# A change to a kernel

A Trainium2 kernel in raw Bass. Each change is traced through the code before it is run; then its result is given, and at the end why.

## The inputs

From the reference program:

~~~python
kernel_name = 'mk_adj_ffn_d2_adj_r2_b4b8c9'
~~~

The reference program's inputs, by name, type and shape:

~~~text
x: float32 [4096, 256]
adj: float32 [4096, 4096]
L0_gnn_W: float32 [256, 256]
L0_gnn_b: float32 [256]
L0_ffn_Wg: float32 [256, 8]
L0_ffn_bg: float32 [8]
L0_ffn_W1: float32 [8, 256, 1024]
L0_ffn_b1: float32 [8, 1024]
L0_ffn_W2: float32 [8, 1024, 256]
L0_ffn_b2: float32 [8, 256]
L1_gnn_W: float32 [256, 256]
L1_gnn_b: float32 [256]
~~~

## The kernel

This version passes the check below. Parts that the changes do not touch are left out, as marked.

~~~python
import concourse.bass as bass
from concourse import mybir
P = 128
T = 4096
NT = T // P
D = 256
DC = D // P
F = 1024
FC = F // P
E = 8
G = 8
NG = NT // G
SWEEP = 1024
NS = T // SWEEP
OT = SWEEP // P
JU = 4
NJG = NT // JU
SLOT = 256
# ... lines 19 to 21 left out
BLOCKS = 2 * MAX_PAIRS * SR
WS = 64.0
YS = 256.0
EPS = 1e-5
F32 = mybir.dt.float32
F16 = mybir.dt.float16
I32 = mybir.dt.int32
U8 = mybir.dt.uint8
# ... lines 30 to 32 left out
ds = bass.ds
UNITS = 2 * E * DC
W2_UNIT0 = E * DC
STAGES = 4
class Steps:
    def __init__(self, eng, sem, base=0):
        self.eng, self.sem, self.base, self.n = eng, sem, base, 0
    def did(self, ins):
        ins.then_inc(self.sem, 1)
        self.n += 1
    def wait(self):
        self.eng.wait_ge(self.sem, self.base + self.n)
    def link(self, ins):
        self.did(ins)
        self.wait()
def program(nc, x, adjT, W0, b0, Wg, bg, W1, b1t, W2, b2, WL, bL, identity, upper, out):
    adj8 = nc.dram_tensor("adj8", [NS, P, NT, SWEEP], U8, kind="Internal").ap()
    ln_rows = nc.dram_tensor("ln_rows", [T + P, 2 * D], F16, kind="Internal").ap()
    x_rows = nc.dram_tensor("x_rows", [T + P, D], F32, kind="Internal").ap()
    end = nc.sbuf_usable_end - 32
    bottom = -(-nc.sbuf_base // 64) * 64
    X_AT = (end - NT * D * 4) // 64 * 64
    W_AT = X_AT + NT * D * 4 - UNITS * 2 * 1024 * 2
    size = {F32: 4, F16: 2, I32: 4, U8: 1}
    class Region:
        def __init__(self, at, top):
            self.at, self.top = at, top
        def __call__(self, name, shape, dt):
            n = size[dt]
            for k in shape[1:]:
                n *= k
            t = nc.alloc_sbuf_tensor_at(name, shape, dt, offset=self.at)
            self.at += -(-n // 64) * 64
            assert self.at <= self.top, (name, self.at, self.top)
            return t
    keep = Region(bottom, W_AT)
    ident = keep("ident", [P, P], F32)
    ident16 = keep("ident16", [P, P], F16)
    before = keep("before", [P, P], F32)
    ones = keep("ones", [P, P], F32)
    zeros16 = keep("zeros16", [P, P], F16)
    b0_all = keep("b0_all", [P, D], F32)
    bL_all = keep("bL_all", [P, D], F32)
    bg_all = keep("bg_all", [P, E], F32)
    w0s = keep("w0s", [P, 2, DC, D], F16)
# ... lines 78 to 84 stand in the diff
    ve = keep("ve", [P, G], F32)
    std = keep("std", [P, G], F32)
    rstd = keep("rstd", [P, G], F32)
    nt1 = keep("nt1", [P, G], F32)
    nt2 = keep("nt2", [P, G], F32)
    degp = keep("degp", [P, NS, NT], F32)
    rdeg = keep("rdeg", [P, NT], F32)
    dinv = keep("dinv", [P, NT], F32)
    tokens = keep("tokens", [P, BLOCKS + 2 * SR], I32)
    gates = keep("gates", [P, BLOCKS], F32)
    table = keep("table", [P, 64], I32)
    xn = keep("xn", [P, 2, D], F32)
    WORK_AT = keep.at
# ... lines 98 to 106 stand in the diff
        if name not in sems:
            sems[name] = nc.alloc_semaphore(name)
        return sems[name]
    def norm_stats(v, st, tile, tag, turn):
        st.did(v.memset(carry[:, 0:1], 0.0))
        for b in range(G):
            st.did(v.bn_stats(stats[:, b, :], tile(b)))
        st.wait()
# ... lines 115 to 117 left out
        st.wait()
        v.tensor_scalar(ve[:, :], mv[:, :, 1], EPS, None, ALU.add).then_inc(sem(tag + "var_ready"), 1)
# ... lines 120 to 126 left out
    NORM_STEPS = 2 * G + 8
    V_NORM3 = NORM_STEPS + G + 28
    def norm_root(a, tag, turn):
        a.wait_ge(sem(tag + "var_ready"), turn + 1)
        a.activation(std[:, :], ve[:, :], ACT.Sqrt).then_inc(sem(tag + "std_ready"), 1)
    def transpose_tile(pe, src, dst):
        for c in range(DC):
            last = pe.transpose(dst[:, c * P:(c + 1) * P], src[:, c * P:(c + 1) * P], ident[:, :])
        return last
    def product(pe, dst, hi, lo, w):
        k = 0
        for c in range(DC):
            for left, right in ((hi, 0), (lo, 0), (hi, 1)):
# ... lines 140 to 157 stand in the diff
              (wg_sb[:, :, :], Wg.rearrange("(c p) n -> p c n", p=P)),
# ... lines 159 to 192 stand in the diff
            v.sem_inc(sem("adj_h_ready"), JU)
# ... lines 194 to 293 stand in the diff
            pe.sem_inc(sem("xT_ps_ready"), 2)
            pe.sem_inc(sem("hid_ps_ready"), 2)
# ... lines 296 to 337 stand in the diff
    second = w("second", [P, NT, E], F32)
    both = w("both", [P, NT, E], F32)
    rev = w("rev", [P, E], F32)
# ... lines 341 to 348 left out
    cnt = w("cnt", [P, NT], F32)
# ... lines 350 to 358 left out
    spare_i = w("spare_i", [P, 1], I32)
    spare = w("spare", [P, 1], F32)
# ... lines 361 to 367 stand in the diff
        return ap.unsqueeze(1).broadcast_to([P, NT, E])
    def over_experts(ap):
        return ap.unsqueeze(2).broadcast_to([P, NT, E])
# ... lines 371 to 380 stand in the diff
                            dst = dst.rearrange("p (f d) -> p f d", d=D)
                            src = src.rearrange("a p f d -> p (a f) d")
                        else:
                            src = src.rearrange("a p f -> p (a f)")
                        sp.dma_start(dst, src).then_inc(sem(f"unit_loaded{b}"), 16)
            for g in range(NG):
                mine_v = lambda rows: rows[g * G * P:(g + 1) * G * P, :].rearrange("(n p) d -> p n d", p=P)
                sp.wait_ge(sem("gn_ready"), 2 + (g + 1) * G)
# ... lines 389 to 419 stand in the diff
            st.link(v.tensor_tensor(col[3][:, :], dinv[:, :], dinv[:, :], ALU.mult))
            st.link(v.tensor_tensor(col[2][:, :], col[3][:, :], col[1][:, :], ALU.mult))
            st.link(v.tensor_scalar(col[3][:, :], col[2][:, :], -0.5, 1.5, ALU.mult, ALU.add))
# ... lines 423 to 425 left out
            per = NORM_STEPS
            with v.Fori(0, NG) as g:
                n = g * G
                st = Steps(v, sem("v_norm1"), g * per)
                v.wait_ge(sem("x1_ready"), n + G)
# ... lines 431 to 438 left out
                                        mv[:, k, 0:1], rstd[:, k:k + 1], ALU.subtract, ALU.mult).then_inc(sem("gn_ready"), 1)
# ... lines 440 to 504 left out
            with v.Fori(0, NT // 2) as h:
                for i in range(4):
# ... lines 507 to 510 left out
                    for k, factor in enumerate((number, wt[i % 2])):
                        last = v.tensor_scalar(blk_hot[i][:, k, :], count[:, 0:BLOCKS], blk[:, i % 2, ds(n, 1)],
                                               factor[:, ds(n, 1)], ALU.is_equal, ALU.mult)
                    last.then_inc(sem("blk_hot_ready"), 1)
# ... lines 515 to 523 left out
            st.did(v.tensor_copy(gates[:, :], pb[5][:, BLOCKS:2 * BLOCKS]))
            st.link(v.tensor_scalar(lack[:, :], pb[5][:, 0:BLOCKS], 0.0, spare[:, 0:1], ALU.is_equal, ALU.mult))
            st.link(v.tensor_tensor(lack[:, :], pb[5][:, 0:BLOCKS], lack[:, :], ALU.add))
# ... lines 527 to 539 stand in the diff
            a.sem_inc(sem("gT_ready"), 2)
            a.wait_ge(sem("cnt_ready"), 1)
            a.activation(col[2][:, :], col[1][:, :], ACT.Sqrt).then_inc(sem("cnt_root"), 1)
# ... lines 543 to 549 stand in the diff
                if g + 1 < NG:
                    means(g + 1)
                norm_root(a, "n1_", g)
                for k in range(G + 1):
                    if k < G:
                        a.wait_ge(sem("gn_ready"), n + k + 1 + 2)
                        a.copy(rows16[:, n + k, 0:D], xn[:, k % 2, :]).then_inc(sem("rows_hi_ready"), 1)
                    if k >= 1:
# ... lines 558 to 560 left out
                        a.copy(gT[:, q % 2, :], pb[q % 2][:, 0:D]).then_inc(sem("gT_ready"), 1)
# ... lines 562 to 575 stand in the diff
            pe.sem_inc(sem("gates_used"), 2)
            with pe.Fori(0, NG) as g:
                n = g * G
                for k in range(G + 1):
                    if k < G:
                        pe.wait_ge(sem("gn_ready"), n + k + 1 + 2)
                        pe.wait_ge(sem("gT_ready"), n + k + 1)
                        transpose_tile(pe, xn[:, k % 2, :], pb[k % 2]).then_inc(sem("gT_ps_ready"), 1)
                    if k >= 1:
                        q = k - 1
                        pe.wait_ge(sem("gT_ready"), n + q + 1 + 2)
                        for c in range(DC):
                            last = pe.matmul(pb[2][:, ds((n + q) * E, E)], gT[:, q % 2, c * P:(c + 1) * P], wg_sb[:, c, :],
# ... lines 589 to 599 left out
            with pe.Fori(0, NT // 2) as h:
                for i in range(4):
# ... lines 602 to 604 left out
                    pe.matmul(pb[5][:, 0:2 * BLOCKS], row_hot[i][:, :], blk_hot[i][:, :, :].rearrange("p k a -> p (k a)"),
                              start=False, stop=False, skip_group_check=True).then_inc(sem("inverse_used"), 1)
# ... lines 607 to 610 left out
    act_h = [w(f"act_h{i}", [P, 2, FC, SLOT], F16) for i in range(2)]
    y = [w(f"y{i}", [P, SR, D], F32) for i in range(2)]
    FQ = FC // 2
# ... lines 614 to 621 stand in the diff
            pool.sem_inc(sem("token_ready"), 1)
            pairs = pool.value_load(table[0:1, PAIRS_AT:PAIRS_AT + 1], min_val=1, max_val=MAX_PAIRS)
            def gather(s, i):
                pool.tensor_copy(token[i][:, :], tokens[:, ds(s * SR, SR)]).then_inc(sem("token_ready"), 1)
                pool.wait_ge(sem("token_ready"), s + 2)
                pool.sem_inc(sem("waited"), 1)
# ... lines 628 to 642 left out
                    pool.sem_inc(sem("waited"), 1)
# ... lines 644 to 647 left out
                        pool.sem_inc(sem("waited"), 1)
# ... lines 649 to 653 left out
        def _(pe):
# ... lines 655 to 657 left out
            def transposes(i):
                dst = pb[i][:, :].bitcast(F16).rearrange("p (h c n) -> p h c n", h=2, c=DC)
                for h in range(2):
                    for c in range(DC):
                        for r in range(SR):
                            last = pe.transpose(dst[:, h, c, r * P:(r + 1) * P],
                                                rows[i][:, r, h * D + c * P:h * D + (c + 1) * P], ident16[:, :])
                last.then_inc(sem("rT_ps_ready"), 1)
            pe.wait_ge(sem("rows_loaded0"), 16 * SR)
            transposes(0)
            with pe.Fori(0, pairs) as pr:
                for i in range(2):
# ... lines 670 to 672 left out
                    for q in range(FQ):
                        pe.wait_ge(sem("act_f_ready"), s * FQ + q + 1)
                        for k in range(2):
                            f = 2 * q + k
                            m = 0
# ... lines 678 to 684 stand in the diff
                    pe.wait_ge(sem(f"rows_loaded{1 - i}"), (pr + i) * (16 * SR) + 16 * SR)
# ... lines 686 to 688 left out
                    for q in range(FQ):
                        pe.wait_ge(sem("act_h_ready"), s * FQ + q + 1 + FQ)
                        for k in range(2):
                            f = 2 * q + k
                            for ah, wh in ((0, 0), (0, 1), (1, 0)):
                                for r in range(SR):
                                    last = pe.matmul(pb[6 + r][:, 0:D], act_h[i][:, ah, f, r * P:(r + 1) * P],
# ... lines 696 to 700 left out
        def _(a):
            a.sem_inc(sem("act_f_ready"), FQ)
            pairs = a.value_load(table[0:1, PAIRS_AT:PAIRS_AT + 1], min_val=1, max_val=MAX_PAIRS)
            with a.Fori(0, pairs) as pr:
                for i in range(2):
                    s = pr * 2 + i
                    e = a.value_load(table[0:1, ds(s, 1)], min_val=0, max_val=E - 1)
                    for q in range(FQ):
                        a.wait_ge(sem("act_ps_ready"), s * FQ + q + 1)
                        a.wait_ge(sem("act_h_ready"), s * FQ + q + 1)
                        for k in range(2):
                            last = a.activation(act_f[q][:, k, :], pb[2 + q][:, k * SLOT:(k + 1) * SLOT], ACT.Gelu,
                                                bias=b1_sb[:, ds(e * FC + (2 * q + k), 1)], scale=1.0 / WS)
                        last.then_inc(sem("act_f_ready"), 1)
        @block.vector
        def _(v):
            v.sem_inc(sem("rT_ready"), 1)
            v.sem_inc(sem("act_h_ready"), FQ)
            v.sem_inc(sem("y_taken"), 2)
            v.sem_inc(sem("y_scaled"), SR)
            pairs = v.value_load(table[0:1, PAIRS_AT:PAIRS_AT + 1], min_val=1, max_val=MAX_PAIRS)
# ... lines 722 to 727 stand in the diff
                for i in range(2):
                    s = pr * 2 + i
                    e = v.value_load(table[0:1, ds(s, 1)], min_val=0, max_val=E - 1)
                    v.wait_ge(sem("y_ps_ready"), s + 1)
                    for q in range(FQ):
                        v.wait_ge(sem("act_f_ready"), s * FQ + q + 1 + FQ)
                        hi = act_h[i][:, 0, 2 * q:2 * q + 2, :]
                        v.tensor_copy(hi, act_f[q][:, :, :]).then_inc(sem("act_hi_ready"), 1)
                        v.wait_ge(sem("act_hi_ready"), s * FQ + q + 1)
# ... lines 737 to 742 left out
                    for r in range(SR):
                        last = v.scalar_tensor_tensor(out=y_f[:, r, :], in0=pb[6 + r][:, 0:D], scalar=1.0 / WS,
# ... lines 745 to 755 left out
    AFTER_FEAT = w.at
    scale = nc.alloc_sbuf_tensor_at("scale", [P, G], F32, offset=AFTER_FEAT)
# ... lines 758 to 761 left out
        def _(sp):
            for g in range(NG):
                sp.dma_start(x_sb[:, g * G:(g + 1) * G, :], x_rows[g * G * P:(g + 1) * G * P, :].rearrange("(n p) d -> p n d", p=P)
                             ).then_inc(sem("x2_loaded"), 16)
                sp.wait_ge(sem("x2_loaded"), g * 16 + 16)
# ... lines 767 to 791 left out
        def _(a):
            a.sem_inc(sem("own_ready"), 2)
            with a.Fori(0, NG) as g:
                n = g * G
                norm_root(a, "n2_", g)
                for k in range(G):
                    a.wait_ge(sem("scaled_ready"), n + k + 1)
                    a.mul(feat[:, ds(n + k, 1), 0, :].rearrange("p a d -> p (a d)"), shift_f[:, k % 2, :], YS
                          ).then_inc(sem("feat_hi_ready"), 1)
                    a.activation(own[:, ds(n + k, 1), :].rearrange("p a d -> p (a d)"), shift_f[:, k % 2, :], ACT.Copy,
                                 scale=dinv[:, ds(n + k, 1)]).then_inc(sem("own_ready"), 1)
# ... lines 803 to 834 left out
    mine = lambda s: pb[4 * (s % 2):4 * (s % 2) + 4]
    other = lambda s: pb[4 * ((s + 1) % 2):4 * ((s + 1) % 2) + 4]
    with nc.Block() as block:
        @block.sync
        def _(sp):
            with sp.Fori(0, NS) as s:
                with sp.Fori(0, NJG // 2) as jp:
                    for i in range(2):
                        sp.wait_ge(sem("flags_ready"), ((s * (NJG // 2) + jp) * 2 + i) * JU + JU)
                        sp.dma_start(packed[i][:, :, :], adj8[ds(s, 1), :, ds((jp * 2 + i) * JU, JU), :].rearrange("a p j i -> p (a j) i")
                                     ).then_inc(sem(f"packed_loaded{i}"), 16)
            sp.wait_ge(sem("out_ready"), NG)
            sp.dma_start(out_v[:, (NG - 1) * G:, :], z[:, :, :]).then_inc(sem("last_stored"), 16)
            sp.wait_ge(sem("last_stored"), 16)
# ... lines 849 to 1004 left out
            def tile_sums(s, turn, jg, b):
                pe.wait_ge(sem("flags_ready"), turn * JU + b + 1 + 2 * JU)
                for i in range(OT):
                    for h in range(2):
                        last = pe.matmul(mine(s)[i // 2][:, (i % 2) * D:(i % 2 + 1) * D], flags[b][:, i * P:(i + 1) * P],
                                         feat[:, ds(jg * JU + b, 1), h, :].rearrange("p a d -> p (a d)"),
                                         start=False, stop=False, skip_group_check=True)
                last.then_inc(sem("flags_used"), 1)
# ... lines 1013 to 1076 left out
~~~

## The check

Each version is built for the chip and then run in the instruction-level simulator with its race detector on. The run must end, and the outputs must be finite and agree with the reference within bounds. A version can fail by a data race, a semaphore race, a deadlock, NaN or inf, wrong values, a read of memory that it has not written, or a refusal by the build. The simulator fills memory that was never written with NaN and refuses most reads of bytes that still belong to an earlier tile.

## Change 1, to the kernel above

~~~diff
--- before.py
+++ after.py
@@ -78,7 +78,6 @@
     wLs = keep("wLs", [P, 2, DC, D], F16)
     wg_sb = keep("wg_sb", [P, DC, E], F32)
     b1_sb = keep("b1_sb", [P, E * FC], F32)
-    b2_all = keep("b2_all", [P, E, D], F32)
     stats = keep("stats", [P, G, 6], F32)
     mv = keep("mv", [P, G, 2], F32)
     carry = keep("carry", [P, 2], F32)
@@ -98,9 +97,13 @@
     x_sb = Region(X_AT, end)("x_sb", [P, NT, D], F32)
     experts = Region(W_AT, end)("experts", [P, UNITS, 2, 1024], F16)
     work = Region(WORK_AT, W_AT)
-    agg = work("agg", [P, NT, D + 1], F32)
+    agg = work("agg", [P, NT, D], F32)
     rows16 = agg[:, :, :].bitcast(F16)
     AFTER_AGG = work.at
+    HALF_UNIT = 512
+    w1_flat = experts[:, 0:W2_UNIT0, :, :].rearrange("p u h (k f) -> p (u h k) f", f=HALF_UNIT)
+    def w1_part(half, h):
+        return w1_flat[:, ds(half * 2 + h, 1), :].rearrange("p a f -> p (a f)")
     pb = [nc.alloc_psum_tensor(f"bank{i}", [P, 512], F32) for i in range(8)]
     sems = {}
     def sem(name):
@@ -140,18 +143,25 @@
                 last = pe.matmul(dst[:, 0:D], left[:, c, :], w[:, right, c, :], start=(k == 0), stop=(k == 3 * DC - 1))
                 k += 1
         return last
-    w = Region(W_AT, X_AT)
-    hid_hi = w("hid_hi", [P, NT, D + 1], F16)
+    w = Region(W_AT + W2_UNIT0 * 4096, end)
+    hid_hi = w("hid_hi", [P, NT, D], F16)
     hid_lo = w("hid_lo", [P, NT, D], F16)
     adj_f = [w(f"adj_f{b}", [P, SWEEP], F32) for b in range(JU)]
     adj_h = [w(f"adj_h{b}", [P, SWEEP], F16) for b in range(JU)]
-    adj_b = [w(f"adj_b{b}", [P, SWEEP], U8) for b in range(JU)]
     w = Region(AFTER_AGG, W_AT)
+    adj_b = w("adj_b", [P, JU, SWEEP], U8)
+    seen = w("seen", [P, NS, SWEEP], F16)
     xT_hi = w("xT_hi", [P, 2, DC, P], F16)
     xT_lo = w("xT_lo", [P, 2, DC, P], F16)
     hid_f = w("hid_f", [P, 2, D], F32)
-    w_f = w("w_f", [P, 2, DC, D], F32)
     zrow = w("zrow", [P, 2 * D], F16)
+    ones16 = w("ones16", [P, 1], F16)
+    stats0 = w("stats0", [P, NT, 6], F32)
+    mv0 = w("mv0", [P, NT, 2], F32)
+    norm0 = [w(f"norm0{i}", [P, NT], F32) for i in range(5)]
+    half_f = w("half_f", [P, 2, DC, D], F32)
+    w_f = half_f
+    assert 2 * W2_UNIT0 == NS * NJG
     consts = [(ident[:, :], identity), (before[:, :], upper),
               (w_f[:, 0, :, :], W0.rearrange("(c p) n -> p c n", p=P)),
               (w_f[:, 1, :, :], WL.rearrange("(c p) n -> p c n", p=P)),
@@ -159,34 +169,56 @@
               (b0_all[:, :], b0.rearrange("(a n) -> a n", a=1).partition_broadcast(P)),
               (bL_all[:, :], bL.rearrange("(a n) -> a n", a=1).partition_broadcast(P)),
               (bg_all[:, :], bg.rearrange("(a n) -> a n", a=1).partition_broadcast(P)),
-              (b1_sb[:, :], b1t),
-              (b2_all[:, :, :].rearrange("p e n -> p (e n)"), b2.rearrange("(a e) n -> a (e n)", a=1).partition_broadcast(P))]
+              (b1_sb[:, :], b1t)]
     x_v = x.rearrange("(n p) d -> p n d", p=P)
     adj_v = adjT.rearrange("(j p) i -> j p i", p=P)
-    PROJ = G + 3
+    W1_half = W1.rearrange("e (c p) (h f) -> h (e c) p f", p=P, f=HALF_UNIT)
+    half_v = half_f[:, :, :, :].rearrange("p a c n -> p (a c n)")[:, 0:HALF_UNIT]
+    mine = lambda s: pb[4 * (s % 2):4 * (s % 2) + 4]
+    other = lambda s: pb[4 * ((s + 1) % 2):4 * ((s + 1) % 2) + 4]
+    COUNT_BANK = 0
+    assert NS % 2 == 0 and COUNT_BANK < 4
+    STEPS0 = JU + 3
     with nc.Block() as block:
         @block.sync
         def _(sp):
             for dst, src in consts:
                 sp.dma_start(dst, src).then_inc(sem("consts_loaded"), 16)
-            for g in range(NG):
-                sp.dma_start(x_sb[:, g * G:(g + 1) * G, :], x_v[:, g * G:(g + 1) * G, :]).then_inc(sem("x_loaded"), 16)
-                sp.wait_ge(sem("x_loaded"), g * 16 + 16)
-            with sp.Fori(0, NS) as s:
-                with sp.Fori(0, NJG) as jg:
-                    for b in range(JU):
-                        sp.wait_ge(sem("adj_h_ready"), s * NT + jg * JU + b + 1)
-                        sp.dma_start(adj_f[b][:, :], adj_v[ds(jg * JU + b, 1), :, ds(s * SWEEP, SWEEP)].rearrange("a p i -> p (a i)")
-                                     ).then_inc(sem(f"adj_f_full{b}"), 16)
+            with sp.Fori(0, 2) as h:
+                with sp.Fori(0, NS // 2) as k:
+                    with sp.Fori(0, NJG) as jg:
+                        for b in range(JU):
+                            sp.wait_ge(sem("adj_h_ready"), h * (NS // 2 * NT) + k * NT + jg * JU + b + 1)
+                            sp.dma_start(adj_f[b][:, :], adj_v[ds(jg * JU + b, 1), :, ds(h * (NS // 2 * SWEEP) + k * SWEEP, SWEEP)]
+                                         .rearrange("a p i -> p (a i)")).then_inc(sem(f"adj_f_full{b}"), 16)
+                        sp.wait_ge(sem("w1_lo"), h * (NS // 2 * NJG) + k * NJG + jg + 1)
+                        sp.dma_start(half_v, W1_half[ds(h, 1), ds(k * NJG + jg, 1)].rearrange("a b p f -> p (a b f)")
+                                     ).then_inc(sem("w1_loaded"), 16)
         @block.gpsimd
         def _(pool):
             pool.memset(zrow[:, :].bitcast(F32), 0.0).then_inc(sem("zrow_set"), 1)
             pool.memset(ones[:, :], 1.0).then_inc(sem("ones_set"), 1)
-            pool.memset(hid_hi[:, :, D:D + 1], 1.0).then_inc(sem("ones_set"), 1)
+            pool.memset(ones16[:, :], 1.0).then_inc(sem("ones_set"), 1)
             pool.memset(zeros16[:, :], 0.0).then_inc(sem("ones_set"), 1)
+            pool.memset(seen[:, :, :].bitcast(F32), 0.0).then_inc(sem("seen_ready"), 1)
             pool.wait_ge(sem("zrow_set"), 1)
             pool.dma_start(ln_rows[T:, :], zrow[:, 0:2 * D]).then_inc(sem("spare_zeroed"), 16)
             pool.dma_start(x_rows[T:, :], zrow[:, :].bitcast(F32)).then_inc(sem("spare_zeroed"), 16)
+            pool.sem_inc(sem("seen_ready"), JU - 1)
+            pool.wait_ge(sem("w_lo_ready"), 2)
+            pool.sem_inc(sem("w1_lo"), 1)
+            for s in range(NS):
+                total = seen[:, s, :]
+                with pool.Fori(0, NJG) as jg:
+                    for b in range(JU):
+                        q = jg * JU + (s * NT + b)
+                        pool.wait_ge(sem("adj_h_ready"), q + 1 + JU)
+                        pool.wait_ge(sem("seen_ready"), q + JU)
+                        pool.tensor_tensor(total, total, adj_h[b][:, :], ALU.add).then_inc(sem("seen_ready"), 1)
+                    u = jg + s * NJG
+                    pool.wait_ge(sem("w1_hi"), u + 1)
+                    pool.sem_inc(sem("waited"), 1)
+                    pool.tensor_tensor(w1_part(u, 1), half_v, w1_part(u, 0), ALU.subtract).then_inc(sem("w1_lo"), 1)
             pool.wait_ge(sem("spare_zeroed"), 32)
         @block.vector
         def _(v):
@@ -194,100 +226,138 @@
             v.sem_inc(sem("xT_lo_ready"), 2)
             v.sem_inc(sem("hid_f_ready"), 2)
             v.sem_inc(sem("hid_lo_ready"), 2)
-            st = Steps(v, sem("v_const"))
+            def flags_tile(s, turn, b):
+                q = turn * JU + b
+                v.wait_ge(sem(f"adj_f_full{b}"), turn * 16 + 16)
+                v.wait_ge(sem("adj_h_used"), q + 1)
+                v.wait_ge(sem("adj_b_ready"), q + 1)
+                v.wait_ge(sem("seen_ready"), q + 1)
+                v.tensor_scalar(adj_h[b][:, :], adj_f[b][:, :], 0.0, None, ALU.not_equal).then_inc(sem("adj_h_ready"), 1)
+            def hidden_step(n, k):
+                if k < JU:
+                    v.wait_ge(sem("xT_ps_ready"), n + k + 1)
+                    v.tensor_scalar(xn[:, k % 2, :], agg[:, ds(n + k, 1), :].rearrange("p a d -> p (a d)"),
+                                    mv0[:, ds(n + k, 1), 0:1].rearrange("p a d -> p (a d)"), norm0[1][:, ds(n + k, 1)],
+                                    ALU.subtract, ALU.mult).then_inc(sem("xn_ready"), 1)
+                if 0 <= k - 1 < JU:
+                    q = k - 1
+                    v.wait_ge(sem("xT_hi_ready"), n + q + 1)
+                    v.wait_ge(sem("hid_ps_ready"), n + q + 1)
+                    v.tensor_tensor(xT_lo[:, q % 2, :, :].rearrange("p c n -> p (c n)"), pb[4 + q % 2][:, 0:D],
+                                    xT_hi[:, q % 2, :, :].rearrange("p c n -> p (c n)"), ALU.subtract
+                                    ).then_inc(sem("xT_lo_ready"), 1)
+                if 0 <= k - 2 < JU:
+                    q = k - 2
+                    v.wait_ge(sem("hid_ps_ready"), n + q + 1 + 2)
+                    v.wait_ge(sem("hid_lo_ready"), n + q + 1)
+                    v.wait_ge(sem("hid_hi_ready"), n + q + 1)
+                    v.scalar_tensor_tensor(out=hid_f[:, q % 2, :], in0=pb[6 + q % 2][:, 0:D], scalar=1.0 / WS,
+                                           in1=b0_all[:, :], op0=ALU.mult, op1=ALU.add).then_inc(sem("hid_f_ready"), 1)
+                if 0 <= k - 3 < JU:
+                    q = k - 3
+                    v.wait_ge(sem("hid_hi_ready"), n + q + 1 + 2)
+                    v.tensor_tensor(hid_lo[:, ds(n + q, 1), :].rearrange("p a d -> p (a d)"), hid_f[:, q % 2, :],
+                                    hid_hi[:, ds(n + q, 1), :].rearrange("p a d -> p (a d)"), ALU.subtract
+                                    ).then_inc(sem("hid_lo_ready"), 1)
+            st = Steps(v, sem("v_norm0"))
+            var, r, t1, t2, root = norm0
+            for n in range(NT):
+                if n % G == 0:
+                    v.wait_ge(sem(f"x_loaded{n // G}"), 16)
+                    st.did(v.memset(carry[:, 0:1], 0.0))
+                st.did(v.bn_stats(stats0[:, n, :], agg[:, n, :]))
+                if n % G == G - 1:
+                    st.wait()
+            for n in range(NT):
+                st.did(v.bn_aggr(mv0[:, n, :], stats0[:, n, :]))
+            st.wait()
+            v.tensor_scalar(var[:, :], mv0[:, :, 1], EPS, None, ALU.add).then_inc(sem("n0_var_ready"), 1)
+            v.wait_ge(sem("n0_std_ready"), 1)
+            st.link(v.reciprocal(r[:, :], root[:, :]))
+            st.link(v.tensor_tensor(t1[:, :], r[:, :], r[:, :], ALU.mult))
+            st.link(v.tensor_tensor(t2[:, :], t1[:, :], var[:, :], ALU.mult))
+            st.link(v.tensor_scalar(t1[:, :], t2[:, :], -0.5, 1.5, ALU.mult, ALU.add))
+            st.link(v.tensor_tensor(t2[:, :], t1[:, :], r[:, :], ALU.mult))
+            st.link(v.tensor_copy(r[:, :], t2[:, :]))
             v.wait_ge(sem("consts_loaded"), 16 * len(consts))
             v.tensor_copy(ident16[:, :], ident[:, :]).then_inc(sem("ident16_ready"), 1)
-            v.wait_ge(sem("w_hi_ready"), 2)
             for k, ws in enumerate((w0s, wLs)):
-                last = v.scalar_tensor_tensor(out=ws[:, 1, :, :], in0=w_f[:, k, :, :], scalar=WS, in1=ws[:, 0, :, :],
-                                              op0=ALU.mult, op1=ALU.subtract)
-                last.then_inc(sem("w_lo_ready"), 1)
-            per = NORM_STEPS
-            with v.Fori(0, NG) as g:
-                st = Steps(v, sem("v_norm0"), g * per)
-                v.wait_ge(sem("x_loaded"), g * 16 + 16)
-                norm_stats(v, st, lambda b: x_sb[:, ds(g * G + b, 1), :].rearrange("p a d -> p (a d)"), "n0_", g)
-                assert st.n == per
-                for k in range(PROJ):
-                    n, b = g * G, k % 2
-                    if k < G:
-                        v.wait_ge(sem("xT_ps_ready"), n + k + 1)
-                        v.tensor_scalar(xn[:, b, :], x_sb[:, ds(n + k, 1), :].rearrange("p a d -> p (a d)"),
-                                        mv[:, k, 0:1], rstd[:, k:k + 1], ALU.subtract, ALU.mult).then_inc(sem("xn_ready"), 1)
-                    if 0 <= k - 1 < G:
-                        q = k - 1
-                        v.wait_ge(sem("xT_hi_ready"), n + q + 1)
-                        v.wait_ge(sem("hid_ps_ready"), n + q + 1)
-                        v.tensor_tensor(xT_lo[:, q % 2, :, :].rearrange("p c n -> p (c n)"), pb[q % 2][:, 0:D],
-                                        xT_hi[:, q % 2, :, :].rearrange("p c n -> p (c n)"), ALU.subtract
-                                        ).then_inc(sem("xT_lo_ready"), 1)
-                    if 0 <= k - 2 < G:
-                        q = k - 2
-                        v.wait_ge(sem("hid_ps_ready"), n + q + 1 + 2)
-                        v.wait_ge(sem("hid_lo_ready"), n + q + 1)
-                        v.wait_ge(sem("hid_hi_ready"), n + q + 1)
-                        v.scalar_tensor_tensor(out=hid_f[:, q % 2, :], in0=pb[2 + q % 2][:, 0:D], scalar=1.0 / WS,
-                                               in1=b0_all[:, :], op0=ALU.mult, op1=ALU.add).then_inc(sem("hid_f_ready"), 1)
-                    if 0 <= k - 3 < G:
-                        q = k - 3
-                        v.wait_ge(sem("hid_hi_ready"), n + q + 1 + 2)
-                        v.tensor_tensor(hid_lo[:, ds(n + q, 1), :].rearrange("p a d -> p (a d)"), hid_f[:, q % 2, :],
-                                        hid_hi[:, ds(n + q, 1), 0:D].rearrange("p a d -> p (a d)"), ALU.subtract
-                                        ).then_inc(sem("hid_lo_ready"), 1)
-            with v.Fori(0, NS) as s:
+                v.wait_ge(sem("w_hi_ready"), k + 1)
+                v.scalar_tensor_tensor(out=ws[:, 1, :, :], in0=w_f[:, k, :, :], scalar=WS, in1=ws[:, 0, :, :],
+                                       op0=ALU.mult, op1=ALU.subtract).then_inc(sem("w_lo_ready"), 1)
+            for k in range(STEPS0):
+                hidden_step(0, k)
+            with v.Fori(0, NJG - 1) as jg:
+                for k in range(STEPS0):
+                    if k < JU:
+                        flags_tile(0, jg, k)
+                    hidden_step((jg + 1) * JU, k)
+            for b in range(JU):
+                flags_tile(0, NJG - 1, b)
+            for s in range(1, NS):
                 with v.Fori(0, NJG) as jg:
                     for b in range(JU):
-                        q = s * NT + jg * JU + b
-                        v.wait_ge(sem(f"adj_f_full{b}"), (s * NJG + jg) * 16 + 16)
-                        v.wait_ge(sem("adj_h_used"), q + 1)
-                        v.wait_ge(sem("adj_b_ready"), q + 1)
-                        v.tensor_scalar(adj_h[b][:, :], adj_f[b][:, :], 0.0, None, ALU.not_equal
-                                        ).then_inc(sem("adj_h_ready"), 1)
+                        flags_tile(s, jg + s * NJG, b)
         @block.scalar
         def _(a):
             a.sem_inc(sem("adj_b_ready"), JU)
-            for b in range(JU):
-                a.sem_inc(sem(f"adj_b_stored{b}"), 16)
+            a.sem_inc(sem("adj_b_stored"), 16)
             a.sem_inc(sem("hid_hi_ready"), 2)
+            for g in range(NG):
+                a.dma_start(agg[:, g * G:(g + 1) * G, :], x_v[:, g * G:(g + 1) * G, :]).then_inc(sem(f"x_loaded{g}"), 16)
             a.wait_ge(sem("consts_loaded"), 16 * len(consts))
             for k, ws in enumerate((w0s, wLs)):
                 a.mul(ws[:, 0, :, :], w_f[:, k, :, :], WS).then_inc(sem("w_hi_ready"), 1)
-            with a.Fori(0, NG) as g:
-                norm_root(a, "n0_", g)
-                for k in range(PROJ):
-                    n = g * G
-                    if 0 <= k - 1 < G:
-                        q = k - 1
-                        a.wait_ge(sem("xT_ps_ready"), n + q + 1 + 2)
-                        a.wait_ge(sem("hid_ps_ready"), n + q + 1)
-                        a.copy(xT_hi[:, q % 2, :, :].rearrange("p c n -> p (c n)"), pb[q % 2][:, 0:D]
-                               ).then_inc(sem("xT_hi_ready"), 1)
-                    if 0 <= k - 2 < G:
-                        q = k - 2
-                        a.wait_ge(sem("hid_f_ready"), n + q + 1 + 2)
-                        a.copy(hid_hi[:, ds(n + q, 1), 0:D].rearrange("p a d -> p (a d)"), hid_f[:, q % 2, :]
-                               ).then_inc(sem("hid_hi_ready"), 1)
-            with a.Fori(0, NS) as s:
-                with a.Fori(0, NJG) as jg:
-                    for b in range(JU):
-                        q = s * NT + jg * JU + b
-                        a.wait_ge(sem("adj_h_ready"), q + 1 + JU)
-                        a.wait_ge(sem(f"adj_b_stored{b}"), (s * NJG + jg) * 16 + 16)
-                        a.activation(adj_b[b][:, :], adj_h[b][:, :], ACT.Copy,
-                                     accum_out=degp[:, ds(s, 1), ds(jg * JU + b, 1)].rearrange("p a j -> p (a j)")
-                                     ).then_inc(sem("adj_b_ready"), 1)
-                        a.wait_ge(sem("adj_b_ready"), q + 1 + JU)
-                        a.dma_start(adj8[ds(s, 1), :, ds(jg * JU + b, 1), :].rearrange("a p j i -> p (a j i)"),
-                                    adj_b[b][:, :]).then_inc(sem(f"adj_b_stored{b}"), 16)
-                for i in range(OT):
-                    if i < OT - 1:
-                        a.wait_ge(sem("sums_ready"), (s * NJG + NJG - 1) * (OT - 1) + i + 1)
-                    else:
-                        a.wait_ge(sem("adj_h_used"), s * NT + NT + JU)
-                    a.copy(agg[:, ds(s * OT + i, 1), :].rearrange("p a d -> p (a d)"), pb[i][:, 0:D + 1]
-                           ).then_inc(sem("sums_taken"), 1)
+            a.wait_ge(sem("n0_var_ready"), 1)
+            a.activation(norm0[4][:, :], norm0[0][:, :], ACT.Sqrt).then_inc(sem("n0_std_ready"), 1)
+            def pack(s, turn, jg, b):
+                q = turn * JU + b
+                a.wait_ge(sem("adj_h_ready"), q + 1 + JU)
+                if b == 0:
+                    a.wait_ge(sem("adj_b_stored"), turn * 16 + 16)
+                a.activation(adj_b[:, b, :], adj_h[b][:, :], ACT.Copy,
+                             accum_out=degp[:, s, ds(jg * JU + b, 1)]).then_inc(sem("adj_b_ready"), 1)
+            def end_turn(s, turn, jg):
+                a.wait_ge(sem("adj_b_ready"), turn * JU + JU + JU)
+                a.dma_start(adj8[s, :, ds(jg * JU, JU), :], adj_b[:, :, :]).then_inc(sem("adj_b_stored"), 16)
+                a.wait_ge(sem("w1_loaded"), turn * 16 + 16)
+                a.mul(half_v, half_v, WS).then_inc(sem("w1_scaled"), 1)
+                a.wait_ge(sem("w1_scaled"), turn + 1)
+                a.copy(w1_part(turn, 0), half_v).then_inc(sem("w1_hi"), 1)
+            def hidden_step(n, k):
+                if 0 <= k - 1 < JU:
+                    q = k - 1
+                    a.wait_ge(sem("xT_ps_ready"), n + q + 1 + 2)
+                    a.wait_ge(sem("hid_ps_ready"), n + q + 1)
+                    a.copy(xT_hi[:, q % 2, :, :].rearrange("p c n -> p (c n)"), pb[4 + q % 2][:, 0:D]
+                           ).then_inc(sem("xT_hi_ready"), 1)
+                if 0 <= k - 2 < JU:
+                    q = k - 2
+                    a.wait_ge(sem("hid_f_ready"), n + q + 1 + 2)
+                    a.copy(hid_hi[:, ds(n + q, 1), :].rearrange("p a d -> p (a d)"), hid_f[:, q % 2, :]
+                           ).then_inc(sem("hid_hi_ready"), 1)
+            for k in range(STEPS0):
+                hidden_step(0, k)
+            with a.Fori(0, NJG - 1) as jg:
+                for k in range(STEPS0):
+                    if k < JU:
+                        pack(0, jg, jg, k)
+                    hidden_step((jg + 1) * JU, k)
+                end_turn(0, jg, jg)
             for b in range(JU):
-                a.wait_ge(sem(f"adj_b_stored{b}"), 16 * NS * NJG + 16)
+                pack(0, NJG - 1, NJG - 1, b)
+            end_turn(0, NJG - 1, NJG - 1)
+            for s in range(NS):
+                if s:
+                    with a.Fori(0, NJG) as jg:
+                        for b in range(JU):
+                            pack(s, jg + s * NJG, jg, b)
+                        end_turn(s, jg + s * NJG, jg)
+                a.wait_ge(sem("adj_h_used"), (s + 1) * NT + JU)
+                for i in range(OT // 2):
+                    n = s * OT + 2 * i
+                    a.copy(agg[:, n:n + 2, :].rearrange("p a d -> p (a d)"), mine(s)[i][:, :]).then_inc(sem("sums_taken"), 1)
+            a.wait_ge(sem("adj_b_stored"), 16 * NS * NJG + 16)
         @block.tensor
         def _(pe):
             pe.sem_inc(sem("adj_h_used"), JU)
@@ -296,42 +366,59 @@
             pe.wait_ge(sem("consts_loaded"), 16 * len(consts))
             pe.wait_ge(sem("ones_set"), 3)
             pe.wait_ge(sem("w_lo_ready"), 2)
-            with pe.Fori(0, NG) as g:
-                for k in range(G + 1):
-                    n = g * G
-                    if k < G:
-                        pe.wait_ge(sem("xn_ready"), n + k + 1)
-                        pe.wait_ge(sem("xT_lo_ready"), n + k + 1)
-                        transpose_tile(pe, xn[:, k % 2, :], pb[k % 2]).then_inc(sem("xT_ps_ready"), 1)
-                    if k >= 1:
-                        q = k - 1
-                        pe.wait_ge(sem("xT_lo_ready"), n + q + 1 + 2)
-                        pe.wait_ge(sem("hid_f_ready"), n + q + 1)
-                        product(pe, pb[2 + q % 2], xT_hi[:, q % 2, :, :], xT_lo[:, q % 2, :, :], w0s
-                                ).then_inc(sem("hid_ps_ready"), 1)
+            def hidden_transpose(n, k):
+                pe.wait_ge(sem("xn_ready"), n + k + 1)
+                pe.wait_ge(sem("xT_lo_ready"), n + k + 1)
+                transpose_tile(pe, xn[:, k % 2, :], pb[4 + k % 2]).then_inc(sem("xT_ps_ready"), 1)
+            def hidden_product(n, q):
+                pe.wait_ge(sem("xT_lo_ready"), n + q + 1 + 2)
+                pe.wait_ge(sem("hid_f_ready"), n + q + 1)
+                product(pe, pb[6 + q % 2], xT_hi[:, q % 2, :, :], xT_lo[:, q % 2, :, :], w0s
+                        ).then_inc(sem("hid_ps_ready"), 1)
+            def tile_sums(s, turn, jg, b):
+                pe.wait_ge(sem("adj_h_ready"), turn * JU + b + 1 + JU)
+                for i in range(OT):
+                    for part in (hid_hi, hid_lo):
+                        last = pe.matmul(mine(s)[i // 2][:, (i % 2) * D:(i % 2 + 1) * D], adj_h[b][:, i * P:(i + 1) * P],
+                                         part[:, ds(jg * JU + b, 1), :].rearrange("p a d -> p (a d)"),
+                                         start=False, stop=False, skip_group_check=True)
+                last.then_inc(sem("adj_h_used"), 1)
+            def open_sums(s):
+                for bank in mine(s):
+                    pe.matmul(bank[:, :], zeros16[:, :], w0s[:, :, 0, :], start=True, stop=False, skip_group_check=True)
+            for k in range(JU + 1):
+                if k < JU:
+                    hidden_transpose(0, k)
+                if k:
+                    hidden_product(0, k - 1)
+            open_sums(0)
+            with pe.Fori(0, NJG - 1) as jg:
+                n = (jg + 1) * JU
+                pe.wait_ge(sem("hid_lo_ready"), jg * JU + JU + 2)
+                for b in range(JU):
+                    tile_sums(0, jg, jg, b)
+                    hidden_transpose(n, b)
+                    if b:
+                        hidden_product(n, b - 1)
+                hidden_product(n, JU - 1)
             pe.wait_ge(sem("hid_lo_ready"), NT + 2)
-            pe.sem_inc(sem("sums_taken"), OT)
-            with pe.Fori(0, NS) as s:
-                for i in range(OT):
-                    pe.wait_ge(sem("sums_taken"), s * OT + i + 1)
-                    pe.matmul(pb[i][:, 0:D + 1], zeros16[:, :], hid_hi[:, 0, :], start=True, stop=False, skip_group_check=True)
+            for b in range(JU):
+                tile_sums(0, NJG - 1, NJG - 1, b)
+            for s in range(1, NS):
+                if s >= 2:
+                    pe.wait_ge(sem("sums_taken"), (s - 1) * (OT // 2))
+                open_sums(s)
                 with pe.Fori(0, NJG) as jg:
                     for b in range(JU):
-                        q = s * NT + jg * JU + b
-                        pe.wait_ge(sem("adj_h_ready"), q + 1 + JU)
-                        for i in range(OT):
-                            block_T = adj_h[b][:, i * P:(i + 1) * P]
-                            pe.matmul(pb[i][:, 0:D + 1], block_T, hid_hi[:, ds(jg * JU + b, 1), :].rearrange("p a d -> p (a d)"),
-                                      start=False, stop=False, skip_group_check=True)
-                            last = pe.matmul(pb[i][:, 0:D], block_T, hid_lo[:, ds(jg * JU + b, 1), :].rearrange("p a d -> p (a d)"),
-                                             start=False, stop=(b == JU - 1), skip_group_check=True)
-                            if b == JU - 1 and i < OT - 1:
-                                last.then_inc(sem("sums_ready"), 1)
-                        last.then_inc(sem("adj_h_used"), 1)
+                        tile_sums(s, jg + s * NJG, jg, b)
+            pe.wait_ge(sem("sums_taken"), (NS - 1) * (OT // 2))
+            pe.wait_ge(sem("seen_ready"), NS * NT + JU)
+            for n in range(NT):
+                pe.matmul(pb[COUNT_BANK][:, n:n + 1], seen[:, n // OT, (n % OT) * P:(n % OT + 1) * P], ones16[:, :],
+                          start=True, stop=True)
     w = Region(AFTER_AGG, W_AT)
     stage = [w(f"stage{b}", [P, 1024], F32) for b in range(STAGES)]
     gT = w("gT", [P, 2, D], F32)
-    w = Region(W_AT + W2_UNIT0 * 4096, X_AT)
     score = w("score", [P, NT, E], F32)
     key = w("key", [P, NT, E], F32)
     first = w("first", [P, NT, E], F32)
@@ -361,7 +448,6 @@
     row_hot = [w(f"row_hot{i}", [P, P], F32) for i in range(4)]
     blk_hot = [w(f"blk_hot{i}", [P, 2, BLOCKS], F32) for i in range(4)]
     lack = w("lack", [P, BLOCKS], F32)
-    W1_u = W1.rearrange("e (c p) f -> (e c) p f", p=P)
     W2_u = W2.rearrange("e (h f p) d -> (e h) p f d", p=P, f=FC // 2)
     PAIRS_AT = 2 * MAX_PAIRS
     def over_tiles(ap):
@@ -371,10 +457,12 @@
     with nc.Block() as block:
         @block.sync
         def _(sp):
-            def load_units(part, view, n):
+            for g in range(NG):
+                sp.dma_start(x_sb[:, g * G:(g + 1) * G, :], x_v[:, g * G:(g + 1) * G, :]).then_inc(sem(f"x_again{g}"), 16)
+            def load_units(view, n):
                 with sp.Fori(0, n // STAGES) as turn:
                     for b in range(STAGES):
-                        sp.wait_ge(sem("unit_lo"), part + turn * STAGES + b + 1)
+                        sp.wait_ge(sem("unit_lo"), turn * STAGES + b + 1)
                         dst = stage[b][:, :]
                         src = view[ds(turn * STAGES + b, 1)]
                         if len(src.shape) == 4:
@@ -389,31 +477,37 @@
                 sp.dma_start(mine_v(x_rows), x_sb[:, g * G:(g + 1) * G, :]).then_inc(sem("x1_stored"), 16)
                 sp.wait_ge(sem("rows_lo_ready"), 2 + (g + 1) * G)
                 sp.dma_start(mine_v(ln_rows), rows16[:, g * G:(g + 1) * G, 0:2 * D]).then_inc(sem("ln_stored"), 16)
-            load_units(0, W1_u, W2_UNIT0)
-            load_units(W2_UNIT0, W2_u, UNITS - W2_UNIT0)
+            load_units(W2_u, UNITS - W2_UNIT0)
             sp.wait_ge(sem("x1_stored"), 16 * NG)
             sp.wait_ge(sem("ln_stored"), 16 * NG)
         @block.gpsimd
         def _(pool):
+            pool.sem_inc(sem("unit_lo"), STAGES)
             pool.iota(slots_i[:, :], [[1, 2 * MAX_PAIRS]], base=0, channel_multiplier=0).then_inc(sem("slots_ready"), 1)
             pool.iota(number_i[:, :], [[P, NT]], base=1, channel_multiplier=1).then_inc(sem("slots_ready"), 1)
             pool.iota(count_i[:, :], [[1, P]], base=0, channel_multiplier=0).then_inc(sem("slots_ready"), 1)
             pool.iota(spare_i[:, :], [[1, 1]], base=T + 1, channel_multiplier=1).then_inc(sem("slots_ready"), 1)
-            with pool.Fori(0, NG) as g:
-                for b in range(G):
-                    tile = x_sb[:, ds(g * G + b, 1), :].rearrange("p a d -> p (a d)")
-                    pool.wait_ge(sem("mean_ready"), g * G + b + 1)
-                    pool.tensor_tensor(tile, tile, agg[:, ds(g * G + b, 1), 0:D].rearrange("p a d -> p (a d)"), ALU.add
-                                       ).then_inc(sem("x1_ready"), 1)
+            for g in range(NG):
+                pool.wait_ge(sem(f"x_again{g}"), 16)
+                for n in range(g * G, (g + 1) * G):
+                    pool.wait_ge(sem("mean_ready"), n + 1)
+                    pool.tensor_tensor(x_sb[:, n, :], x_sb[:, n, :], agg[:, n, :], ALU.add).then_inc(sem("x1_ready"), 1)
+            with pool.Fori(0, (UNITS - W2_UNIT0) // STAGES) as turn:
+                for b in range(STAGES):
+                    u = turn * STAGES + b
+                    pool.wait_ge(sem("unit_hi"), u + 1)
+                    pool.sem_inc(sem("waited"), 1)
+                    pool.tensor_tensor(experts[:, ds(u + W2_UNIT0, 1), 1, :].rearrange("p a f -> p (a f)"), stage[b][:, :],
+                                       experts[:, ds(u + W2_UNIT0, 1), 0, :].rearrange("p a f -> p (a f)"), ALU.subtract
+                                       ).then_inc(sem("unit_lo"), 1)
         @block.vector
         def _(v):
             v.sem_inc(sem("gn_ready"), 2)
             v.sem_inc(sem("rows_lo_ready"), 2)
-            v.sem_inc(sem("unit_lo"), STAGES)
             st = Steps(v, sem("v_deg"))
             st.link(v.tensor_reduce(col[0][:, :], degp[:, :, :].rearrange("p s j -> p j s"), AX, ALU.add))
             v.reciprocal(rdeg[:, :], col[0][:, :]).then_inc(sem("rdeg_ready"), 1)
-            st.link(v.tensor_scalar(cnt[:, :], agg[:, :, D], 1.0, None, ALU.add))
+            st.link(v.tensor_scalar(cnt[:, :], pb[COUNT_BANK][:, 0:NT], 1.0, None, ALU.add))
             v.tensor_scalar(col[1][:, :], cnt[:, :], 1e-30, None, ALU.max).then_inc(sem("cnt_ready"), 1)
             v.wait_ge(sem("cnt_root"), 1)
             st.link(v.reciprocal(dinv[:, :], col[2][:, :]))
@@ -527,13 +621,6 @@
             st.did(v.tensor_scalar(tokens[:, 0:BLOCKS], lack[:, :], -1.0, None, ALU.add))
             st.link(v.tensor_scalar(tokens[:, BLOCKS:BLOCKS + 2 * SR], spare[:, 0:1].broadcast_to([P, 2 * SR]), -1.0, None, ALU.add))
             v.sem_inc(sem("routing_done"), 1)
-            with v.Fori(0, UNITS // STAGES) as turn:
-                for b in range(STAGES):
-                    u = turn * STAGES
-                    v.wait_ge(sem("unit_hi"), u + b + 1)
-                    v.scalar_tensor_tensor(out=experts[:, ds(u + b, 1), 1, :].rearrange("p a f -> p (a f)"), in0=stage[b][:, :],
-                                           scalar=WS, in1=experts[:, ds(u + b, 1), 0, :].rearrange("p a f -> p (a f)"),
-                                           op0=ALU.mult, op1=ALU.subtract).then_inc(sem("unit_lo"), 1)
         @block.scalar
         def _(a):
             a.sem_inc(sem("rows_hi_ready"), 2)
@@ -543,7 +630,7 @@
             a.wait_ge(sem("rdeg_ready"), 1)
             def means(g):
                 for n in range(g * G, (g + 1) * G):
-                    a.activation(agg[:, n, 0:D], agg[:, n, 0:D], ACT.Copy, scale=rdeg[:, n:n + 1]).then_inc(sem("mean_ready"), 1)
+                    a.activation(agg[:, n, :], agg[:, n, :], ACT.Copy, scale=rdeg[:, n:n + 1]).then_inc(sem("mean_ready"), 1)
             means(0)
             for g in range(NG):
                 n = g * G
@@ -562,14 +649,16 @@
             a.wait_ge(sem("logits_ready"), 1)
             a.activation(score[:, :, :].rearrange("p n e -> p (n e)"), key[:, :, :].rearrange("p n e -> p (n e)"),
                          ACT.Exp).then_inc(sem("exp_ready"), 1)
-            a.wait_ge(sem("routing_done"), 1)
             a.wait_ge(sem("x1_stored"), 16 * NG)
-            for part, n in ((0, W2_UNIT0), (W2_UNIT0, UNITS - W2_UNIT0)):
-                with a.Fori(0, n // STAGES) as turn:
-                    for b in range(STAGES):
-                        a.wait_ge(sem(f"unit_loaded{b}"), (part // STAGES) * 16 + turn * 16 + 16)
-                        a.mul(experts[:, ds(turn * STAGES + part + b, 1), 0, :].rearrange("p a f -> p (a f)"), stage[b][:, :], WS
-                              ).then_inc(sem("unit_hi"), 1)
+            a.wait_ge(sem("gn_ready"), NT + 2)
+            with a.Fori(0, (UNITS - W2_UNIT0) // STAGES) as turn:
+                for b in range(STAGES):
+                    u = turn * STAGES + b
+                    a.wait_ge(sem(f"unit_loaded{b}"), turn * 16 + 16)
+                    a.mul(stage[b][:, :], stage[b][:, :], WS).then_inc(sem("unit_scaled"), 1)
+                    a.wait_ge(sem("unit_scaled"), u + 1)
+                    a.copy(experts[:, ds(u + W2_UNIT0, 1), 0, :].rearrange("p a f -> p (a f)"), stage[b][:, :]
+                           ).then_inc(sem("unit_hi"), 1)
         @block.tensor
         def _(pe):
             pe.sem_inc(sem("gT_ps_ready"), 2)
@@ -614,8 +703,13 @@
     token = [w(f"token{i}", [P, SR], I32) for i in range(2)]
     token_y = w("token_y", [P, SR], I32)
     y_f = w("y_f", [P, SR, D], F32)
+    b2_all = w("b2_all", [P, E, D], F32)
     UH = 1024 // D
     with nc.Block() as block:
+        @block.sync
+        def _(sp):
+            sp.dma_start(b2_all[:, :, :].rearrange("p e n -> p (e n)"), b2.rearrange("(a e) n -> a (e n)", a=1).partition_broadcast(P)
+                         ).then_inc(sem("b2_loaded"), 16)
         @block.gpsimd
         def _(pool):
             pool.sem_inc(sem("y_free"), 2)
@@ -678,7 +772,7 @@
                             for c in range(DC):
                                 for wh, xh in ((0, 0), (0, 1), (1, 0)):
                                     last = pe.matmul(pb[2 + q][:, k * SLOT:(k + 1) * SLOT],
-                                                     experts[:, ds(e * DC + c, 1), wh, f * P:(f + 1) * P].rearrange("p a m -> p (a m)"),
+                                                     w1_part(e * DC + (f // FQ * W2_UNIT0 + c), wh)[:, (f % FQ) * P:(f % FQ + 1) * P],
                                                      rT[i][:, xh, c, :], start=(m == 0), stop=(m == 5))
                                     m += 1
                         last.then_inc(sem("act_ps_ready"), 1)
@@ -722,6 +816,7 @@
             def take_rows(i):
                 v.tensor_copy(rT[i][:, :, :, :].rearrange("p h c n -> p (h c n)"), pb[i][:, :].bitcast(F16)
                               ).then_inc(sem("rT_ready"), 1)
+            v.wait_ge(sem("b2_loaded"), 16)
             v.wait_ge(sem("rT_ps_ready"), 1 + 1)
             take_rows(0)
             with v.Fori(0, pairs) as pr:
~~~

### Trace

1. Hunks in order.
 - `b2_all` leaves `keep`.
 - `agg` narrows to [P,32,256]; `w1_flat`/`w1_part` view expert units 0..15.
 - Block 1 buffers move: `hid_*`, `adj_f`, `adj_h` in the W2 half; `adj_b`, `seen`, `stats0`, `mv0`, `norm0`, `half_f` after `agg`.
 - sync loads adjacency plus one W1 half unit per turn (`w1_loaded`); Pool sums `seen` and makes the W1 low halves (`seen_ready`, `w1_lo`).
 - Vector, Scalar and PE interleave the hidden projection (banks 4..7) with sweep 0 (banks 0..3); sweeps alternate bank halves; counts go to bank 0.
 - Block 2: score scratch moves below `W_AT`, x is reloaded (`x_again`), W2 low halves go to Pool, and `routing_done` is no longer waited for.
 - Block 3: `b2_all` is loaded there; W1 is read through `w1_part`.

2. Upper layout. UNITS = 32 at 4096 bytes is 131072, ending at the end of `x_sb`. `W_AT + 16*4096` leaves 65536 bytes. `hid_hi` 16384, `hid_lo` 16384, `adj_f` 16384 and `adj_h` 8192 total 57344, so they fit. They miss units 0..15, which W1 fills during block 1. `x_sb` (last 32768 bytes) overlaps `adj_f`/`adj_h`, but block 1 now loads x into `agg`, and `x_sb` is first written in the next block.

3. Lower layout. Block 1 after `agg`: 4096+8192+1024+1024+2048+1024+64+768+256+640+4096 = 23232. If about 208 KiB is usable (the Trainium skill's SBUF figure), about 81 KB lies below `W_AT`; `keep` is near 13 KB and `agg` 32 KB, leaving about 36 KB. Block 2's printed tiles come to about 29 KB with BLOCKS near 80. Several tile declarations are left out, so an exact total cannot be formed. Small scratch tiles would fit.

4. W1 indexing. `w1_flat` index is u*4+h*2+k over 64 rows; `w1_part(half,h)` is row half*2+h, so turns 0..31 cover rows 0..63. sync at h=1,k=1,jg=7 loads `W1_half[1,15]` on turn 31. The reader uses `e*DC + (f//FQ*16 + c)`: e=7,c=1,f=7 gives 31, columns 384..511. The mapping agrees.

5. Could `half_v` overwrite W0 in `w_f`, the same bytes? sync waits `w1_lo >= 1`, raised after Pool's `wait_ge(sem("w_lo_ready"), 2)`, and each vector low-half op follows `w_hi_ready`. Both reads are over. Later, turn t needs `w1_lo >= t+1`, i.e. subtraction t-1; that followed `w1_hi >= t`, hence the scalar copy. The in-place scale is separated from the copy by `w1_scaled`. Closed.

6. First statistics. x arrives on `x_loaded0..3`, one semaphore each. All `bn_stats` are waited for before `bn_aggr`, and these before `var`. The scalar sqrt answers `n0_var_ready`; each Newton step is linked. Final r = r(1.5-0.5·var·r²), complete before the first scalar-operand use.

7. Projection prologue. Vector k=0 makes xn0; PE transposes to bank 4; vector k=2 waits `xT_ps_ready >= 3`, with 2 initial, so transpose 0 released `xn` slot 0. PE product q waits `xT_lo_ready >= q+3`; vector's hid_f waits `hid_ps_ready >= q+3`. PE transpose 2 waits `xT_lo_ready >= 3`: low half 0 has read bank 4, itself after xT_hi 0. JU is even, so parity holds between groups.

8. Does the interleave deadlock? Turn 0: vector flags 0, xn4; PE sums 0, transpose 4; vector flags 1, xn5, xT_lo4 (scalar needs pack 1, whose flag is already issued). PE does sums 1, transpose 5, product 4. Vector step 2 needs product 4, which precedes sums 2. Step 3 needs transpose 6 and product 5, both before sums 3. Product 7 needs xT_lo7 at step 4 and hid_f5 at step 3. Steps 5 and 6 drain. Turn 6 repeats with n=28. No cycle there.

9. Cross-engine cycle through W1? Scalar `end_turn(t)` needs load t, which needs Pool subtraction t-1, needing `w1_hi >= t` from `end_turn(t-1)` and adds of turn t-1. Vector flags of turn t need adds of turn t-1, behind Pool subtraction t-2. Every arc goes to an earlier turn; turn 0 starts from the initial increment. Closed.

10. Slot reuse. At q=4, vector requires `adj_h_used`, `adj_b_ready`, `seen_ready` >= 5, each with 4 initial, so consumer 0 finished. At q=127 the need is 128 of the eventual 132. `adj_b` at b=0 waits `turn*16+16`: the initial 16 plus every earlier store; the final 528 = 16*32+16 matches.

11. Is `seen_ready` ambiguous? Its memset adds 1 and Pool's `sem_inc` adds 3, possibly before memset completes. Vector's early waits of 1..4 guard no `seen` bytes: they protect `adj_h`, empty of data then. Pool's own first add waits for 4, needing both. Each later add waits for its predecessor, q+4. All increments come from Pool. No data hazard follows; a strict semaphore detector is a small residual risk.

12. Banks. Sweep 0 uses 0..3, projection 4..7. `open_sums(1)` opens 4..7 after `hid_lo_ready >= 34`, which implies all scalar and vector reads of those banks. s=2 waits `sums_taken >= 4`, s=3 waits 8. Counts in bank 0 wait 12, so sweep 2 was copied, while sweep 3 is read from 4..7. Each opener writes all 512 columns as zero times finite `w0s`, setting the written bits.

13. Counts. `seen` is at most 32 per element, exact in fp16. The stationary slice [128,128] times `ones16` sums partitions into column n. `start=True` clears only bits per the Trainium skill's PSUM page, so earlier columns keep data. Vector reads bank 0 next block before releasing `gn_ready >= 3`, which PE's transpose waits for. `ones_set` still gets three increments. The sweep groups end with `stop=False` under `skip_group_check`; the Trainium skill says stop has no hardware effect, though a group check on the count matmuls is a residual risk.

14. `agg` reuse. Scalar overwrites tiles 0..7 with sums after `adj_h_used >= 36`. That follows PE's wait for all of `hid_lo`, so every x read is past. A pair copy of 512 columns matches two 256-wide tiles. `rows16` at 2D fp16 equals exactly one 1024-byte row, so rows do not spill.

15. Block 2. Pool's add waits `x_again{g}` and `mean_ready`. W2 units 24..31 overwrite `x_sb`: scalar waits for `x1_stored` 64 and `gn_ready` 34, covering stores and normalization reads. Dropping `routing_done` is safe since scratch now lies below `W_AT`. Stage reuse waits `unit_lo`; in-place scale is separated by `unit_scaled`. Pool touches SBUF only, and computes WS·W minus hi as before.

16. Block 3. The only printed write of `b2_all` is its DMA, and vector waits `b2_loaded >= 16` before its loop. Its 8192 bytes follow `y_f`; the region's opening line is left out.

17. Weighing: no certain fault found. The riskiest new access is the scalar overwrite of `agg` holding x, closed by `pe.wait_ge(sem("hid_lo_ready"), NT + 2)` ahead of the last sweep 0 sums. Remaining risks are the unformed block 2 space total, the 3-D moving operand `w0s[:, :, 0, :]`, and the early `seen_ready` counts. The forecast is a pass.

Verdict before the run: it passes the check (chance of passing: 77 in 100).

### Result

The version failed with a semaphore race.

~~~text
SemaphoreRace: DVE (I-613) waits for semaphore $110 seen_ready >= 1, which can be met by Pool (I-227) (incremented it to 1) and also by Pool (I-231) (incremented it to 4): on hardware the wait may pass after either.
~~~

## Trying a fix

Step 11 found it: the `seen_ready` memset gives I-227's 1, and `pool.sem_inc(sem("seen_ready"), JU - 1)` brings I-231's 4, possibly first. DVE I-613 is the `q + 1` wait at q=0. A Pool wait for 1 must order the second increment after the first.

~~~diff
--- before.py
+++ after.py
@@ -205,4 +205,5 @@
             pool.dma_start(ln_rows[T:, :], zrow[:, 0:2 * D]).then_inc(sem("spare_zeroed"), 16)
             pool.dma_start(x_rows[T:, :], zrow[:, :].bitcast(F32)).then_inc(sem("spare_zeroed"), 16)
+            pool.wait_ge(sem("seen_ready"), 1)
             pool.sem_inc(sem("seen_ready"), JU - 1)
             pool.wait_ge(sem("w_lo_ready"), 2)
~~~

The increment of 3 now follows the memset's increment, so a wait for 1 is met by the memset and nothing unordered remains. Waits for 2 to 4 count both, and every add follows its predecessor. The total stays 132, and no memory is added. The memset waits for nothing, so no cycle arises. The remaining risk is a later fault that this early stop hid, such as the count matmuls in bank 0. Chance of passing: 77 in 100.

The patched version passed the check.

The run confirms that one added wait clears the semaphore race and that no second fault was behind it in this check; no chip ran the patched version. The patch cures the fault by order and keeps the whole change. It gives up Pool's freedom to issue the later `w1_lo` credit before the memset ends. "must" is too strong: likely the `sem_inc` could instead stand above the memset, as other starting credits stand first.

## Why change 1 failed

The deciding rule is on which increments can meet a wait: one left uncounted that can also meet it is safe only when ordered after the wait, or after the increments counted. By the PSUM page named in step 13, a sequencer instruction waits only for dispatch of earlier work, and `pool.wait_ge(sem("zrow_set"), 1)` covers a different memset.

Before the change the flag writes waited on `adj_h_used` and `adj_b_ready`, each credited by one `sem_inc` of `JU`.

Only the checker objects, by the code: the early waits guard `adj_h` slots that Pool has not yet read, and Pool's first add needs both increments.

The trace in hindsight. Step 11 went wrong in its conclusion. It set down the mechanism, "Pool's `sem_inc` adds 3, possibly before memset completes", then closed with "All increments come from Pool. No data hazard follows". It took a common engine and harmless bytes to settle the matter and left "a small residual risk", which step 17 carried among the remaining risks.

The check lists a semaphore race apart from a data race. The printed flag wait of `q + 1` at q = 0, the memset's increment and the `sem_inc` of `JU - 1` already showed two unordered candidates for the first threshold. With the rule applied, step 17 would have had a fault to be reported, not a residue. The data argument of step 11 holds, but it answers whether a chip is harmed, not whether the check passes.

To carry over. When a change gives a semaphore its starting credit partly by an engine instruction's completion and partly by a `sem_inc`, check, for each threshold that either could meet, that the increment the wait does not count is ordered after the wait or after the increment it counts. One shared issuing engine does not by itself order a completion before a later `sem_inc`, and harmless data does not satisfy this check.
